# A change to a kernel

A Trainium2 kernel in raw Bass. Each change is traced through the code before it is run; then its result is given, and at the end why.

## The inputs

From the reference program:

~~~python
kernel_name = 'mk_seq_preln_d1_jaxref_r8_d2c7a4'
_drawn_inputs = setup_inputs
def setup_inputs(seed: int=0):
    np.random.seed(seed)
    _w = jnp.asarray
    def _L0_attn_setup():
        import jax, jax.numpy as jnp
        import numpy as np
        key = jax.random.key(seed)
        kx, kt = jax.random.split(key)
        b, n, d = (4, 512, 128)
        x = jax.random.normal(kx, (b, n, d), dtype=jnp.float32)
        t = jax.random.normal(kt, (n, d), dtype=jnp.float32)
        return {'x': x, 't': t}
    _L0_attn_in = _L0_attn_setup()
    def _L0_ffn_setup():
        import jax, jax.numpy as jnp
        import numpy as np
        D = 128
        N_EXP = 8
        TOP_K = 1
        key = jax.random.key(seed)
        ks = jax.random.split(key, 7)
        s = 0.02
        return {'x': jax.random.normal(ks[0], (4, 256, D), jnp.float32), 'gate_w': jax.random.normal(ks[1], (D, N_EXP), jnp.float32) * s, 'gate_b': jnp.zeros((N_EXP,), jnp.float32), 'w1': jax.random.normal(ks[2], (N_EXP, D, 4 * D), jnp.float32) * s, 'b1': jnp.zeros((N_EXP, 4 * D), jnp.float32), 'w2': jax.random.normal(ks[3], (N_EXP, 4 * D, D), jnp.float32) * s, 'b2': jnp.zeros((N_EXP, D), jnp.float32)}
    _L0_ffn_in = _L0_ffn_setup()
    _d = {'L0_attn_x': _L0_attn_in['x'], 'L0_attn_t': _L0_attn_in['t'], 'L0_ffn_gate_w': _L0_ffn_in['gate_w'], 'L0_ffn_gate_b': _L0_ffn_in['gate_b'], 'L0_ffn_w1': _L0_ffn_in['w1'], 'L0_ffn_b1': _L0_ffn_in['b1'], 'L0_ffn_w2': _L0_ffn_in['w2'], 'L0_ffn_b2': _L0_ffn_in['b2']}
    _x0 = _d['L0_attn_x']
    _d['L0_attn_x'] = jax.random.normal(jax.random.fold_in(jax.random.key(seed), 1), (4, 512, 128), dtype=_x0.dtype)
    del _x0
    return _d
def setup_inputs(seed=0):
    import zlib
    import numpy as np
    out = dict(_drawn_inputs(seed))
    spreads = {'L0_ffn_gate_b': (0.0, 0.8), 'L0_ffn_b1': (0.0, 0.8), 'L0_ffn_b2': (0.0, 2.0)}
    factors = {'L0_ffn_gate_w': 8.0, 'L0_ffn_w1': 8.0, 'L0_ffn_w2': 8.0}
    for name, (base, spread) in spreads.items():
        noise = np.random.default_rng([zlib.crc32(name.encode()), seed]).standard_normal(out[name].shape)
        drawn = base * np.exp(spread * noise) if base else spread * noise
        out[name] = jnp.asarray(drawn.astype(out[name].dtype))
    for name, factor in factors.items():
        out[name] = (out[name] * factor).astype(out[name].dtype)
    return out
~~~

## The kernel

This version passes the check below.

~~~python
from contextlib import ExitStack
import concourse.bass as bass
from concourse import mybir
P = 128
ALU = mybir.AluOpType
ACT = mybir.ActivationFunctionType
F32 = mybir.dt.float32
I32 = mybir.dt.int32
U32 = mybir.dt.uint32
AX_X = mybir.AxisListType.X
B, N, D = 4, 512, 128
BLK = 2
S = N // BLK // P
KT = N // 2 // P
G = BLK * B * S
NE = 8
FF = 512
C = FF // P
TILES = G + NE - 1
EPS = 1e-5
ROW = D + 4
RSTD, NMR, WGT, TOK = D, D + 1, D + 2, D + 3
REGION = B * N + P
BLANK = NE * REGION
HG = G // BLK
CH = BLK * S
NOB = 4
WARM = 11
ON_ACT = (2, 3, 4, 4)
ON_ACT2 = 2
M_ID, M_RANK, M_ALT, M_PICK, M_CARRY = 0, P, 2 * P, 2 * P + 2, 2 * P + 2 + NE * B
M_IOTA = M_CARRY + NE * (B + 1)
M_REG = M_IOTA + TILES * NE
M_SEED = M_REG + NE
M_COLS = M_SEED + NE
def build(nc, x, taps, gate_w, gate_b, w1, b1, w2, b2, fwd, inv, misc, tok, out):
    with ExitStack() as ctx:
        def sb(name, shape, dt=F32):
            return ctx.enter_context(nc.sbuf_tensor(name, shape, dt))
        def sem(name):
            return ctx.enter_context(nc.semaphore(name))
        x_sb = sb("x_sb", [P, BLK, B, S, D])
        xn = sb("xn", [P, BLK, S, B, D])
        t_sb = sb("t_sb", [P, BLK, S, D])
        fwd_sb = sb("fwd_sb", [P, S, KT, 2, P])
        inv_sb = sb("inv_sb", [P, KT, 2, S, P])
        misc_sb = sb("misc_sb", [P, M_COLS])
        ones_sb = sb("ones_sb", [P, P])
        tok_sb = sb("tok_sb", [P, G], I32)
        gw_sb = sb("gw_sb", [P, NE])
        gb_sb = sb("gb_sb", [P, NE])
        w1_sb = sb("w1_sb", [P, NE, FF])
        w2_sb = sb("w2_sb", [P, NE, C, D])
        b1_sb = sb("b1_sb", [P, NE, C])
        b2_sb = sb("b2_sb", [P, NE, D])
        st = sb("st", [P, G, 6])
        mv = sb("mv", [P, G, 2])
        var = sb("var", [P, G])
        half = sb("half", [P, G])
        rstd = sb("rstd", [P, G])
        nmr = sb("nmr", [P, G])
        ts = sb("ts", [P, KT, BLK, 2, D])
        k0i = sb("k0i", [P, KT, 2, D])
        t_alt = sb("t_alt", [P, KT, 3, D])
        k1r = sb("k1r", [P, KT, D])
        k1i = sb("k1i", [P, KT, 2, D])
        pr = sb("pr", [P, KT, 3, 2, 2, N])
        ya = sb("ya", [P, KT, BLK, 2, N])
        rows = sb("rows", [P, G, ROW])
        xT = sb("xT", [P, G, P])
        df, ex, sc, pos = (sb(n, [P, CH, NE, B]) for n in ("df", "ex", "sc", "pos"))
        oh = sb("oh", [P, CH + 1, NE, 1 + B])
        cum = sb("cum", [P, CH, NE, 1 + B])
        m8 = sb("m8", [P, CH, 4, B])
        free = sb("free", [P, NE])
        cnt = sb("cnt", [P, NE])
        cnti = sb("cnti", [P, 2, NE], I32)
        ends = sb("ends", [P, 3, NE])
        freei = sb("freei", [P, NE], I32)
        slot = sb("slot", [P, G], U32)
        cmp = sb("cmp", [P, 3, TILES, NE])
        ecnt = sb("ecnt", [P, 2, TILES])
        eidx = sb("eidx", [P, TILES], I32)
        tfirst = sb("tfirst", [P, TILES], I32)
        blank = sb("blank", [P, ROW])
        xs = sb("xs", [P, TILES, ROW])
        xsn = sb("xsn", [P, 4, D])
        xsT = sb("xsT", [P, 4, P])
        wst = sb("wst", [P, 4, C, P])
        hT = sb("hT", [P, 2, C, P])
        yb = sb("yb", [P, 2, D])
        ob = sb("ob", [P, NOB, D])
        ib = sb("ib", [P, NOB, 1], U32)
        warm = sb("warm", [P, 2])
        ps = ctx.enter_context(nc.psum_tensor("ps", [P, 8, 512], F32))
        scratch = nc.dram_tensor("scratch", [BLANK + P, ROW], F32)
        x_in = [[sem(f"x_in{k}{h}") for h in range(2)] for k in range(BLK)]
        t_in, fwd_in, inv_in, misc_in, tok_in = (sem(n) for n in ("t_in", "fwd_in", "inv_in", "misc_in", "tok_in"))
        gate_in, w1_in, w2_in, b1_in, b2_in = (sem(n) for n in ("gate_in", "w1_in", "w2_in", "b1_in", "b2_in"))
        dve_step = sem("dve_step")
        pool_step = sem("pool_step")
        ones_set = sem("ones_set")
        half_set = sem("half_set")
        blank_set, blank_out = sem("blank_set"), sem("blank_out")
        free_row, bn_done, seeded = sem("free_row"), sem("bn_done"), sem("seeded")
        var_done, rstd_done, nmr_done = sem("var_done"), sem("rstd_done"), sem("nmr_done")
        xn_act, xn_dve = sem("xn_act"), sem("xn_dve")
        t_spec, t_copied, k0_done, alt_done, k1_done = (sem(n) for n in ("t_spec", "t_copied", "k0_done", "alt_done", "k1_done"))
        x_spec, prods, y_conv = sem("x_spec"), sem("prods"), sem("y_conv")
        y_spec = [sem(f"y_spec{kt}") for kt in range(KT)]
        sums = sem("sums")
        tok_set = sem("tok_set")
        xt_psum, xt_done, logits = sem("xt_psum"), sem("xt_done"), sem("logits")
        df_done, ex_done, oh_done, cum_done, ranked = (sem(n) for n in ("df_done", "ex_done", "oh_done", "cum_done", "ranked"))
        free_done, blanks_out, tfirst_done = sem("free_done"), sem("blanks_out"), sem("tfirst_done")
        eidx_done, slot_done, rows_out = sem("eidx_done"), sem("slot_done"), sem("rows_out")
        xs_in = [sem(f"xs_in{n}") for n in range(TILES)]
        xsn_done, xsT_psum, xsT_done = sem("xsn_done"), sem("xsT_psum"), sem("xsT_done")
        wst_done, h_psum, h_done = sem("wst_done"), sem("h_psum"), sem("h_done")
        y_psum, yb_done, o_done = sem("y_psum"), sem("yb_done"), sem("o_done")
        o_out = [sem(f"o_out{n}") for n in range(NOB)]
        xng = xn.rearrange("p k s b d -> p (k s b) d")
        ident = misc_sb[:, M_ID:M_ID + P]
        rank_w = misc_sb[:, M_RANK:M_RANK + P]
        alt, nalt = misc_sb[:, M_ALT:M_ALT + 1], misc_sb[:, M_ALT + 1:M_ALT + 2]
        pick = misc_sb[:, M_PICK:M_PICK + NE * B]
        carry = misc_sb[:, M_CARRY:M_IOTA]
        iota = misc_sb[0:1, M_IOTA:M_REG].rearrange("p (t e) -> p t e", e=NE)
        region = misc_sb[:, M_REG:M_SEED]
        seed = misc_sb[:, M_SEED:M_COLS]
        lg_ps = [ps[:, c, 0:NE * B] for c in range(CH)]
        rank_ps = [ps[:, c, NE * B:2 * NE * B] for c in range(CH)]
        free_ps = ps[:, 0, 2 * NE * B:2 * NE * B + NE]
        def x_group(g):
            k, s, b = g // HG, g // B % S, g % B
            return x_sb[:, k, b, s, :]
        def load_groups(n):
            return [n // 2 * HG + s * B + n % 2 * 2 + b for s in range(S) for b in range(2)]
        def x_normalized(eng, n):
            eng.wait_ge(xn_act, sum(ON_ACT[:n]))
            eng.wait_ge(xn_dve, sum(4 - a for a in ON_ACT[:n]))
        def halves(a, k, h):
            return a.rearrange("p (k s h b) -> p k h s b", k=BLK, s=S, h=2)[:, k, h]
        def flat(a):
            return a.rearrange("p e g -> p (e g)")
        def by_group(a):
            return a.rearrange("p e g -> p g e")
        def all_e(a):
            return a.unsqueeze(1).to_broadcast([P, NE, B])
        def blank_tails(eng, experts):
            eng.wait_ge(free_done, 1)
            for e in experts:
                r = eng.value_load(freei[0:1, e:e + 1], min_val=0, max_val=BLANK - P)
                eng.dma_start(scratch[bass.ds(r, P), :], blank[:]).then_inc(blanks_out, 16)
        block = ctx.enter_context(nc.Block())
        @block.sync
        def _(sp):
            xv = x.rearrange("b (k p s) d -> k p b (s d)", k=BLK, s=S)
            def load_x(k, h):
                sp.dma_start(x_sb[:, k, 2 * h:2 * h + 2].rearrange("p b s d -> p b (s d)"),
                             xv[k, :, 2 * h:2 * h + 2, :]).then_inc(x_in[k][h], 16)
            load_x(0, 0)
            sp.dma_start(fwd_sb.rearrange("p a b c d -> p (a b c d)"), fwd).then_inc(fwd_in, 16)
            load_x(0, 1)
            load_x(1, 0)
            load_x(1, 1)
            sp.dma_start(inv_sb.rearrange("p a b c d -> p (a b c d)"), inv).then_inc(inv_in, 16)
            sp.dma_start(tok_sb[:], tok).then_inc(tok_in, 16)
            sp.dma_start(gw_sb[:], gate_w).then_inc(gate_in, 16)
            sp.dma_start(gb_sb[0:1, :], gate_b.partition_broadcast(1)).then_inc(gate_in, 16)
            sp.dma_start(b1_sb[:], b1.rearrange("e (p c) -> p e c", c=C)).then_inc(b1_in, 16)
            sp.dma_start(b2_sb.rearrange("p e d -> p (e d)"),
                          b2.rearrange("e d -> (e d)").partition_broadcast(P)).then_inc(b2_in, 16)
            sp.dma_start(w1_sb[:], w1.rearrange("e d f -> d e f")).then_inc(w1_in, 16)
            sp.dma_start(w2_sb.rearrange("p e c d -> p e (c d)"),
                         w2.rearrange("e (p c) d -> p e (c d)", c=C)).then_inc(w2_in, 16)
            sp.wait_ge(blank_set, 2)
            sp.dma_start(scratch[BLANK:BLANK + P, :], blank[:]).then_inc(blanks_out, 16)
            blank_tails(sp, range(0, NE, 2))
            sp.wait_ge(tfirst_done, 1)
            sp.wait_ge(blanks_out, 16 * (NE + 1))
            sp.wait_ge(rows_out, 16 * G)
            for t in range(TILES):
                r = sp.value_load(tfirst[0:1, t:t + 1], min_val=0, max_val=BLANK)
                sp.dma_start(xs[:, t, :], scratch[bass.ds(r, P), :]).then_inc(xs_in[t], 16)
        @block.scalar
        def _(act):
            act.dma_start(t_sb.rearrange("p k s d -> p k (s d)"),
                          taps.rearrange("(k p s) d -> p k (s d)", k=BLK, s=S)).then_inc(t_in, 16)
            act.dma_start(misc_sb[:], misc).then_inc(misc_in, 16)
            act.wait_ge(half_set, 1)
            nc.scalar.activation(warm[:, 1:2], half[:, 0:1], ACT.Identity)
            def normalize(src, g, scale, bias):
                nc.scalar.activation(xng[:, g, :], src, ACT.Identity, bias=bias, scale=scale).then_inc(xn_act, 1)
            for n in range(2 * BLK):
                act.wait_ge(nmr_done, n + 1)
                for g in load_groups(n)[:ON_ACT[n]]:
                    normalize(x_group(g), g, rstd[:, g:g + 1], nmr[:, g:g + 1])
                if n == 1:
                    for kt in range(KT):
                        act.wait_ge(t_spec, kt + 1)
                        nc.scalar.activation(ts[:, kt].rearrange("p k r d -> p (k r d)"), ps[:, 6 + kt, :],
                                             ACT.Copy).then_inc(t_copied, 1)
                    for kt in range(KT):
                        act.wait_ge(t_copied, kt + 1)
                        nc.scalar.activation(k0i[:, kt, 0, :], ts[:, kt, 0, 1, :], ACT.Copy, scale=-1.0).then_inc(k0_done, 1)
                        nc.scalar.activation(k0i[:, kt, 1, :], ts[:, kt, 0, 1, :], ACT.Copy).then_inc(k0_done, 1)
                    act.wait_ge(misc_in, 16)
                    for kt in range(KT):
                        nc.scalar.activation(t_alt[:, kt, 0:2, :], ts[:, kt, 0], ACT.Copy, scale=alt).then_inc(alt_done, 1)
                        nc.scalar.activation(t_alt[:, kt, 2, :], ts[:, kt, 0, 0, :], ACT.Copy, scale=nalt).then_inc(alt_done, 1)
            def gate_exp(c):
                act.wait_ge(df_done, c + 1)
                nc.scalar.activation(flat(ex[:, c]), flat(df[:, c]), ACT.Exp).then_inc(ex_done, 1)
            act.wait_ge(x_spec, 3 * BLK * KT)
            for c in range(CH):
                act.wait_ge(nmr_done, 2 * BLK + c + 1)
                for g in range(B * c, B * c + ON_ACT2):
                    normalize(rows[:, g, 0:D], g, rows[:, g, RSTD:RSTD + 1], rows[:, g, NMR:NMR + 1])
                act.wait_ge(xt_psum, c + 1)
                nc.scalar.activation(xT[:, B * c:B * c + B, :].rearrange("p g d -> p (g d)"),
                                     ps[:, CH + c % 2, :], ACT.Copy).then_inc(xt_done, 1)
                if c >= 1:
                    gate_exp(c - 1)
            gate_exp(CH - 1)
            act.wait_ge(half_set, 1)
            nc.scalar.activation(warm[:, 0:1], half[:, 0:1], ACT.Gelu)
            act.wait_ge(blank_set, 2)
            blank_tails(act, range(1, NE, 2))
            act.wait_ge(b1_in, 16)
            act.wait_ge(eidx_done, 1)
            def step(t, par):
                e = act.value_load(eidx[0:1, t:t + 1], min_val=0, max_val=NE - 1)
                act.wait_ge(h_psum, t + 1)
                if t >= 2:
                    act.wait_ge(y_psum, t - 1)
                for c in range(C):
                    last = nc.scalar.activation(hT[:, par % 2, c, :], ps[:, 2 + par % 2, c * P:(c + 1) * P], ACT.Gelu,
                                                bias=b1_sb[:, bass.ds(e, 1), c])
                last.then_inc(h_done, 1)
            for t in range(TILES):
                step(t, t % 4)
        @block.gpsimd
        def _(pool):
            nc.gpsimd.memset(ones_sb[:], 1.0).then_inc(ones_set, 1)
            nc.gpsimd.memset(half[:], -0.5).then_inc(half_set, 1)
            nc.gpsimd.memset(blank[:, 0:TOK], 0.0).then_inc(blank_set, 1)
            nc.gpsimd.memset(blank.bitcast(I32)[:, TOK:TOK + 1], B * N).then_inc(blank_set, 1)
            pool.wait_ge(half_set, 1)
            def inv_sqrt(n, r, v, w, mr):
                pool.wait_ge(var_done, n + 1)
                nc.gpsimd.tensor_tensor(r, v, w, ALU.pow).then_inc(rstd_done, 1)
                pool.wait_ge(rstd_done, n + 1)
                nc.gpsimd.tensor_tensor(mr, mr, r, ALU.mult).then_inc(nmr_done, 1)
            for n in range(2 * BLK):
                inv_sqrt(n, *(halves(a, n // 2, n % 2) for a in (rstd, var, half, nmr)))
            for kt in range(KT):
                pool.wait_ge(alt_done, 2 * kt + 2)
                nc.gpsimd.tensor_tensor(k1r[:, kt, :], ts[:, kt, 1, 0, :], t_alt[:, kt, 1, :], ALU.subtract).then_inc(k1_done, 1)
                nc.gpsimd.tensor_tensor(k1i[:, kt, 0, :], t_alt[:, kt, 2, :], ts[:, kt, 1, 1, :], ALU.subtract).then_inc(k1_done, 1)
                nc.gpsimd.tensor_tensor(k1i[:, kt, 1, :], t_alt[:, kt, 0, :], ts[:, kt, 1, 1, :], ALU.add).then_inc(k1_done, 1)
            pool.wait_ge(tok_in, 16)
            nc.gpsimd.tensor_copy(rows.bitcast(I32)[:, :, TOK], tok_sb[:]).then_inc(tok_set, 1)
            for n, (kt, term) in enumerate(((0, 0), (1, 0), (0, 1), (1, 1))):
                pool.wait_ge(prods, n + 1)
                nc.gpsimd.tensor_tensor(ya[:, kt, term], pr[:, kt, term, 0], pr[:, kt, term, 1], ALU.add
                                        ).then_inc(sums if term else y_spec[kt], 1)
            pool.wait_ge(prods, 5)
            nc.gpsimd.tensor_tensor(pr[:, 0, 2, 0], pr[:, 0, 2, 0], pr[:, 0, 2, 1], ALU.add).then_inc(sums, 1)
            pool.wait_ge(sums, 3)
            nc.gpsimd.tensor_tensor(ya[:, 0, 1], ya[:, 0, 1], pr[:, 0, 2, 0], ALU.add).then_inc(y_spec[0], 1)
            def scatter(g):
                nc.gpsimd.indirect_dma_start(
                    out=scratch.ap(), out_offset=bass.IndirectOffsetOnAxis(ap=slot[:, g:g + 1], axis=0),
                    in_=rows[:, g, :], in_offset=None).then_inc(rows_out, 16)
            pool.wait_ge(tok_set, 1)
            for c in range(CH):
                g0, g1 = B * c, B * c + B
                inv_sqrt(2 * BLK + c, rows[:, g0:g1, RSTD], var[:, g0:g1], half[:, g0:g1], rows[:, g0:g1, NMR])
            for g in range(G):
                if g % B == 0:
                    pool.wait_ge(slot_done, g // B + 1)
                scatter(g)
            for t in range(TILES):
                pool.wait_ge(o_done, t + 1)
                nc.gpsimd.indirect_dma_start(
                    out=out, out_offset=bass.IndirectOffsetOnAxis(ap=ib[:, t % NOB, :], axis=0),
                    in_=ob[:, t % NOB, :], in_offset=None, bounds_check=B * N - 1, oob_is_err=False
                ).then_inc(o_out[t % NOB], 16)
            for n in range(NOB):
                pool.wait_ge(o_out[n], 16 * len(range(n, TILES, NOB)))
        @block.vector
        def _(dve):
            done = [0]
            def link(ins):
                done[0] += 1
                ins.then_inc(dve_step, 1)
                dve.wait_ge(dve_step, done[0])
            def bn(groups, src):
                for g in groups:
                    last = nc.vector.bn_stats(st[:, g, :], src(g))
                return last
            def aggregate(groups, pick, mr):
                for g in groups:
                    last = nc.vector.bn_aggr(mv[:, g, :], st[:, g, :])
                link(last)
                nc.vector.tensor_scalar(mr, pick(mv[:, :, 0]), -1.0, None, ALU.mult)
                nc.vector.tensor_scalar(pick(var), pick(mv[:, :, 1]), EPS, None, ALU.add).then_inc(var_done, 1)
            def normalize(g, src, r):
                nc.vector.tensor_scalar(xng[:, g, :], src, mv[:, g, 0:1], r, ALU.subtract, ALU.mult).then_inc(xn_dve, 1)
            def stats_x(n):
                dve.wait_ge(x_in[n // 2][n % 2], 16)
                link(bn(load_groups(n), x_group))
                def pick(a):
                    return halves(a, n // 2, n % 2)
                aggregate(load_groups(n), pick, pick(nmr))
            def normalize_x(n):
                dve.wait_ge(rstd_done, n + 1)
                for g in load_groups(n)[ON_ACT[n]:]:
                    normalize(g, x_group(g), rstd[:, g:g + 1])
            stats_x(0)
            normalize_x(0)
            stats_x(1)
            stats_x(2)
            normalize_x(1)
            stats_x(3)
            def times(kt, term, b0=0, b1=B):
                if term == 2:
                    spec = ps[:, 4 + 2 * kt:6 + 2 * kt, :]
                else:
                    spec = ps[:, b0 + kt, :].rearrange("p (r n) -> p r n", r=2)
                spec = spec.rearrange("p r (b d) -> p r b d", d=D)
                re = k1r[:, kt] if term == 1 else ts[:, kt, 0, 0, :]
                im = k1i[:, kt] if term == 1 else k0i[:, kt]
                to = pr[:, kt, term, :, :, b0 * D:b1 * D].rearrange("p n r (b d) -> p n r b d", d=D)
                nc.vector.tensor_tensor(to[:, 0], spec, re.unsqueeze(1).unsqueeze(1).to_broadcast([P, 2, b1 - b0, D]), ALU.mult)
                return nc.vector.tensor_tensor(to[:, 1], spec[:, ::-1], im.unsqueeze(2).to_broadcast([P, 2, b1 - b0, D]),
                                               ALU.mult)
            dve.wait_ge(k0_done, 2 * KT)
            for h in range(2):
                for kt in range(KT):
                    dve.wait_ge(x_spec, 4 * h + 2 * kt + 2)
                    last = times(kt, 0, 2 * h, 2 * h + 2)
                    if h:
                        last.then_inc(prods, 1)
            dve.wait_ge(k1_done, 3 * KT)
            for kt in range(KT):
                times(kt, 1, 0, 2)
                times(kt, 1, 2, 4).then_inc(prods, 1)
            for kt in range(KT):
                dve.wait_ge(x_spec, 10 + 2 * kt)
                times(kt, 2).then_inc(prods, 1)
            dve.wait_ge(prods, 6)
            link(nc.vector.tensor_tensor(pr[:, 1, 2, 0], pr[:, 1, 2, 0], pr[:, 1, 2, 1], ALU.add))
            dve.wait_ge(sums, 2)
            nc.vector.tensor_tensor(ya[:, 1, 1], ya[:, 1, 1], pr[:, 1, 2, 0], ALU.add).then_inc(y_spec[1], 1)
            nc.vector.tensor_copy(oh[:, 0, :, 0], seed).then_inc(seeded, 1)
            def make_x1(c):
                k, s = c // S, c % S
                dve.wait_ge(y_conv, c + 1)
                link(nc.vector.tensor_tensor(rows[:, B * c:B * c + B, 0:D], x_sb[:, k, :, s, :],
                                             ps[:, c, :].rearrange("p (b d) -> p b d", d=D), ALU.add))
                bn(range(B * c, B * c + B), lambda g: rows[:, g, 0:D]).then_inc(bn_done, 1)
            def stats_x1(c):
                g0 = B * c
                dve.wait_ge(bn_done, c + 1)
                aggregate(range(g0, g0 + B), lambda a: a[:, g0:g0 + B], rows[:, g0:g0 + B, NMR])
            def normalize_x1(c):
                dve.wait_ge(rstd_done, 2 * BLK + c + 1)
                for g in range(B * c + ON_ACT2, B * c + B):
                    normalize(g, rows[:, g, 0:D], rows[:, g, RSTD:RSTD + 1])
            def choose(c):
                lg_v = lg_ps[c].rearrange("p (e g) -> p e g", g=B)
                dve.wait_ge(logits, c + 1)
                link(nc.vector.tensor_reduce(m8[:, c, 0], by_group(lg_v), AX_X, ALU.max))
                nc.vector.tensor_tensor(df[:, c], lg_v, all_e(m8[:, c, 0]), ALU.subtract).then_inc(df_done, 1)
                dve.wait_ge(df_done, c + 1)
                link(nc.vector.scalar_tensor_tensor(flat(sc[:, c]), flat(df[:, c]), 0.0, pick, ALU.is_ge, ALU.mult))
                link(nc.vector.tensor_reduce(m8[:, c, 1], by_group(sc[:, c]), AX_X, ALU.max))
                nc.vector.tensor_tensor(oh[:, c, :, 1:], sc[:, c], all_e(m8[:, c, 1]), ALU.is_equal).then_inc(oh_done, 1)
                dve.wait_ge(oh_done, c + 1)
                dve.wait_ge(seeded, c + 1)
                nc.vector.tensor_tensor_scan(flat(cum[:, c]), carry, flat(oh[:, c]), 0.0, ALU.mult, ALU.add).then_inc(cum_done, 1)
                dve.wait_ge(cum_done, c + 1)
                nc.vector.tensor_copy(oh[:, c + 1, :, 0], cum[:, c, :, B]).then_inc(seeded, 1)
            def weigh(c):
                dve.wait_ge(ex_done, c + 1)
                link(nc.vector.tensor_reduce(m8[:, c, 2], by_group(ex[:, c]), AX_X, ALU.add))
                nc.vector.reciprocal(rows[:, B * c:B * c + B, WGT], m8[:, c, 2])
            def place(c):
                dve.wait_ge(ranked, c + 1)
                link(nc.vector.tensor_tensor(pos[:, c], rank_ps[c].rearrange("p (e g) -> p e g", g=B), oh[:, c, :, 1:], ALU.mult))
                link(nc.vector.tensor_reduce(m8[:, c, 3], by_group(pos[:, c]), AX_X, ALU.add))
                nc.vector.tensor_copy(slot[:, B * c:B * c + B], m8[:, c, 3]).then_inc(slot_done, 1)
            make_x1(0)
            stats_x1(0)
            make_x1(1)
            normalize_x1(0)
            stats_x1(1)
            make_x1(2)
            normalize_x1(1)
            stats_x1(2)
            make_x1(3)
            stats_x1(3)
            choose(0)
            normalize_x1(2)
            weigh(0)
            place(0)
            choose(1)
            normalize_x1(3)
            weigh(1)
            place(1)
            choose(2)
            weigh(2)
            place(2)
            choose(3)
            weigh(3)
            place(3)
            dve.wait_ge(free_row, 1)
            link(nc.vector.tensor_copy(free[0:1, :], free_ps[0:1, :]))
            nc.vector.tensor_copy(freei[0:1, :], free[0:1, :]).then_inc(free_done, 1)
            link(nc.vector.tensor_tensor(cnt[0:1, :], free[0:1, :], region[0:1, :], ALU.subtract))
            link(nc.vector.tensor_scalar(cnti[0:1, 0], cnt[0:1, :], float(P - 1), None, ALU.add))
            link(nc.vector.tensor_scalar(cnti[0:1, 1], cnti[0:1, 0], 7, None, ALU.logical_shift_right))
            link(nc.vector.tensor_tensor_scan(ends[0:1, 0], ones_sb[0:1, 0:NE], cnti[0:1, 1], 0.0, ALU.mult, ALU.add))
            link(nc.vector.tensor_tensor(ends[0:1, 1], ends[0:1, 0], cnti[0:1, 1], ALU.subtract))
            def per_tile(a):
                return a.unsqueeze(1).to_broadcast([1, TILES, NE])
            nc.vector.tensor_tensor(cmp[0:1, 0], per_tile(ends[0:1, 0]), iota, ALU.is_le)
            nc.vector.tensor_tensor(cmp[0:1, 1], per_tile(ends[0:1, 1]), iota, ALU.is_le)
            link(nc.vector.tensor_tensor(cmp[0:1, 2], iota, per_tile(ends[0:1, 1]), ALU.subtract))
            nc.vector.tensor_reduce(ecnt[0:1, 0], cmp[0:1, 0], AX_X, ALU.add)
            nc.vector.tensor_tensor(cmp[0:1, 1], cmp[0:1, 1], cmp[0:1, 0], ALU.subtract)
            link(nc.vector.scalar_tensor_tensor(cmp[0:1, 2], cmp[0:1, 2], float(P), per_tile(region[0:1, :]),
                                                ALU.mult, ALU.add))
            link(nc.vector.scalar_tensor_tensor(cmp[0:1, 2], cmp[0:1, 2], float(-BLANK), cmp[0:1, 1], ALU.add, ALU.mult))
            nc.vector.tensor_scalar(eidx[0:1, :], ecnt[0:1, 0], float(NE - 1), None, ALU.min).then_inc(eidx_done, 1)
            link(nc.vector.tensor_reduce(ecnt[0:1, 1], cmp[0:1, 2], AX_X, ALU.add))
            nc.vector.tensor_scalar(tfirst[0:1, :], ecnt[0:1, 1], float(BLANK), None, ALU.add).then_inc(tfirst_done, 1)
            dve.wait_ge(eidx_done, 1)
            dve.wait_ge(w1_in, 16)
            dve.wait_ge(b2_in, 16)
            expert = {}
            def finish(t, par):
                e = expert.pop(t)
                dve.wait_ge(y_psum, t + 1)
                nc.vector.tensor_tensor(yb[:, par % 2, :].unsqueeze(1), ps[:, 4 + par % 2, 0:D].unsqueeze(1),
                                        b2_sb[:, bass.ds(e, 1), :], ALU.add).then_inc(yb_done, 1)
                if t >= NOB:
                    dve.wait_ge(o_out[par], (t - par) * (16 // NOB))
                nc.vector.tensor_copy(ib[:, par, :], xs.bitcast(U32)[:, t, TOK:TOK + 1])
                dve.wait_ge(yb_done, t + 1)
                nc.vector.scalar_tensor_tensor(ob[:, par, :], yb[:, par % 2, :], xs[:, t, WGT:WGT + 1], xs[:, t, 0:D],
                                               ALU.mult, ALU.add).then_inc(o_done, 1)
            def step(t, par):
                if 0 <= t + 2 < TILES:
                    u = t + 2
                    e = expert[u] = dve.value_load(eidx[0:1, u:u + 1], min_val=0, max_val=NE - 1)
                    if u >= 4:
                        dve.wait_ge(h_psum, u - 3)
                    nc.vector.tensor_copy(wst[:, (par + 2) % 4], w1_sb[:, bass.ds(e, 1), :].rearrange("p e (q c) -> p (e c) q", c=C)
                                          ).then_inc(wst_done, 1)
                if t + 3 < TILES:
                    u = t + 3
                    dve.wait_ge(xs_in[u], 16)
                    if u >= 4:
                        dve.wait_ge(xsT_psum, u - 3)
                    nc.vector.tensor_scalar(xsn[:, u % 4, :], xs[:, u, 0:D], xs[:, u, RSTD:RSTD + 1], xs[:, u, NMR:NMR + 1],
                                            ALU.mult, ALU.add).then_inc(xsn_done, 1)
                if 0 <= t + 2 < TILES:
                    dve.wait_ge(xsT_psum, t + 3)
                    nc.vector.tensor_copy(xsT[:, (par + 2) % 4, :], ps[:, par % 2, 0:P]).then_inc(xsT_done, 1)
                if t >= 1:
                    finish(t - 1, (par - 1) % 4)
            for t in range(-3, TILES + 1):
                step(t, t % 4)
        @block.tensor
        def _(pe):
            def transform(dst, kt, ri, rhs):
                for s in range(S):
                    last = nc.tensor.matmul(dst, fwd_sb[:, s, kt, ri, :], rhs[s], start=(s == 0), stop=(s == S - 1))
                return last
            pe.wait_ge(ones_set, 1)
            for _ in range(WARM):
                nc.tensor.matmul(ps[:, 0, 0:P], ones_sb[:], ones_sb[:], start=True, stop=True)
            pe.wait_ge(fwd_in, 16)
            pe.wait_ge(t_in, 16)
            for kt in range(KT):
                for k in range(BLK):
                    for ri in range(2):
                        q = (2 * k + ri) * D
                        last = transform(ps[:, 6 + kt, q:q + D], kt, ri, [t_sb[:, k, s, :] for s in range(S)])
                last.then_inc(t_spec, 1)
            for k, b0, b1 in ((0, 0, 2), (0, 2, 4), (1, 0, 4)):
                x_normalized(pe, 2 * k + b1 // 2)
                for kt in range(KT):
                    for ri in range(2):
                        if k:
                            to = ps[:, 4 + 2 * kt + ri, :]
                        else:
                            to = ps[:, b0 + kt, ri * 2 * D:(ri + 1) * 2 * D]
                        if k and kt:
                            pe.wait_ge(t_copied, ri + 1)
                        transform(to, kt, ri, [xn[:, k, s, b0:b1, :] for s in range(S)]
                                  ).then_inc(x_spec, 1)
            pe.wait_ge(inv_in, 16)
            pe.wait_ge(prods, 4)
            for k in range(BLK):
                for s in range(S):
                    for n, kt in enumerate(reversed(range(KT)) if k else range(KT)):
                        pe.wait_ge(y_spec[kt], k + 1)
                        for ri in range(2):
                            last = nc.tensor.matmul(ps[:, S * k + s, :], inv_sb[:, kt, ri, s, :], ya[:, kt, k, ri, :],
                                                    start=(n == 0 and ri == 0), stop=(n == KT - 1 and ri == 1))
                    last.then_inc(y_conv, 1)
            pe.wait_ge(misc_in, 16)
            pe.wait_ge(gate_in, 32)
            pe.wait_ge(ones_set, 1)
            pe.wait_ge(prods, 6)
            def transposes(c):
                pe.wait_ge(xn_act, sum(ON_ACT) + ON_ACT2 * (c + 1))
                pe.wait_ge(xn_dve, G - sum(ON_ACT) + (B - ON_ACT2) * (c + 1))
                if c >= 2:
                    pe.wait_ge(xt_done, c - 1)
                for b in range(B):
                    last = nc.tensor.transpose(ps[:, CH + c % 2, b * P:(b + 1) * P], xng[:, B * c + b, :], ident)
                last.then_inc(xt_psum, 1)
            def gate_logits(c):
                lg_v = lg_ps[c].rearrange("p (e g) -> p g e", g=B)
                nc.tensor.matmul(lg_v, ones_sb[0:1, :], gb_sb[0:1, :].unsqueeze(1).to_broadcast([1, B, NE]),
                                 start=True, stop=False)
                pe.wait_ge(xt_done, c + 1)
                for b in range(B):
                    last = nc.tensor.matmul(lg_v[:, b, :], xT[:, B * c + b, :], gw_sb[:], start=False, stop=(b == B - 1))
                last.then_inc(logits, 1)
            def ranks(c):
                rank_v = rank_ps[c].rearrange("p (e g) -> p e g", g=B)
                pe.wait_ge(oh_done, c + 1)
                nc.tensor.matmul(rank_v, rank_w, oh[:, c, :, 1:], start=True, stop=False)
                pe.wait_ge(cum_done, c + 1)
                nc.tensor.matmul(rank_v, ones_sb[:], cum[:, c, :, 1:], start=False, stop=True).then_inc(ranked, 1)
            transposes(0)
            gate_logits(0)
            for c in range(1, CH):
                transposes(c)
                ranks(c - 1)
                gate_logits(c)
            ranks(CH - 1)
            nc.tensor.matmul(free_ps, ones_sb[:], cum[:, CH - 1, :, B], start=True, stop=True).then_inc(free_row, 1)
            pe.wait_ge(w2_in, 16)
            pe.wait_ge(eidx_done, 1)
            pe.wait_ge(free_done, 1)
            def step(t, par):
                if t + 2 < TILES:
                    u = t + 2
                    pe.wait_ge(xsn_done, u + 1)
                    if u >= 2:
                        pe.wait_ge(xsT_done, u - 1)
                    nc.tensor.transpose(ps[:, par % 2, 0:P], xsn[:, (par + 2) % 4, :], ident).then_inc(xsT_psum, 1)
                if 0 <= t + 1 < TILES:
                    u = t + 1
                    pe.wait_ge(xsT_done, u + 1)
                    pe.wait_ge(wst_done, u + 1)
                    if u >= 2:
                        pe.wait_ge(h_done, u - 1)
                    for c in range(C):
                        last = nc.tensor.matmul(ps[:, 3 - par % 2, c * P:(c + 1) * P], wst[:, (par + 1) % 4, c, :],
                                                xsT[:, (par + 1) % 4, :], start=True, stop=True)
                    last.then_inc(h_psum, 1)
                if t >= 0:
                    e = pe.value_load(eidx[0:1, t:t + 1], min_val=0, max_val=NE - 1)
                    pe.wait_ge(h_done, t + 1)
                    if t >= 2:
                        pe.wait_ge(yb_done, t - 1)
                    for c in range(C):
                        last = nc.tensor.matmul(ps[:, 4 + par % 2, 0:D], hT[:, par % 2, c, :], w2_sb[:, bass.ds(e, 1), c, :],
                                                start=(c == 0), stop=(c == C - 1))
                    last.then_inc(y_psum, 1)
            for t in range(-2, TILES):
                step(t, t % 4)
_INS = ['L0_attn_x', 'L0_attn_t', 'L0_ffn_gate_w', 'L0_ffn_gate_b', 'L0_ffn_w1', 'L0_ffn_b1', 'L0_ffn_w2', 'L0_ffn_b2']
def _constants(np):
    L = 2 * N // BLK
    k = np.arange(L // 2)
    n = np.arange(N // BLK)
    th = 2 * np.pi * np.outer(n, k + 0.5) / L
    f = np.stack([np.cos(th), -np.sin(th)], 1)
    fwd = f.reshape(P, S, 2, KT, P).transpose(0, 1, 3, 2, 4)
    inv = (f * (2.0 / L)).reshape(P, S, 2, KT, P).transpose(4, 3, 2, 1, 0)
    misc = np.zeros((P, M_COLS))
    misc[:, M_ID:M_ID + P] = np.eye(P)
    misc[:, M_RANK:M_RANK + P] = np.triu(np.ones((P, P)), 1) - 1
    misc[:, M_ALT] = 1 - 2 * (np.arange(P) % 2)
    misc[:, M_ALT + 1] = -misc[:, M_ALT]
    misc[:, M_PICK:M_CARRY] = np.repeat(np.arange(NE, 0, -1), B)
    misc[:, M_CARRY:M_IOTA] = np.tile(np.arange(B + 1) > 0, NE)
    misc[:, M_IOTA:M_REG] = np.repeat(np.arange(TILES), NE)
    misc[:, M_REG:M_SEED] = np.arange(NE) * REGION
    misc[:, M_SEED:] = np.arange(NE) * (REGION // P)
    kk, ss, bb = np.meshgrid(np.arange(BLK), np.arange(S), np.arange(B), indexing="ij")
    tok = (bb * N + kk * (N // BLK) + ss).reshape(1, G) + S * np.arange(P)[:, None]
    return (fwd.reshape(P, -1).astype(np.float32), inv.reshape(P, -1).astype(np.float32),
            misc.astype(np.float32), tok.astype(np.int32))
def kernel(**inputs):
    import numpy as _np
    import concourse.bacc as _bacc
    from concourse import mybir as _mybir
    from concourse.bass_utils import run_bass_kernel_spmd as _run
    nc = _bacc.Bacc("TRN2", target_bir_lowering=False, num_devices=1)
    arrays, args = {}, []
    named = [(n, _np.ascontiguousarray(inputs[n])) for n in _INS]
    named += list(zip(("fwd", "inv", "misc", "tok"), map(_np.ascontiguousarray, _constants(_np))))
    for name, a in named:
        arrays[f"in_{name}_dram"] = a
        args.append(nc.dram_tensor(f"in_{name}_dram", a.shape, _mybir.dt.from_np(a.dtype), kind="ExternalInput").ap())
    out = nc.dram_tensor("out_0_dram", (B * N, D), _mybir.dt.float32, kind="ExternalOutput").ap()
    build(nc, *args, out)
    r = _run(nc, [arrays], core_ids=[0])
    return r.results[0]["out_0_dram"].reshape(B, N, D)
~~~

## The check

Each version is built for the chip and then run in the instruction-level simulator with its race detector on. The run must end, and the outputs must be finite and agree with the reference within bounds. A version can fail by a data race, a semaphore race, a deadlock, NaN or inf, wrong values, a read of memory that it has not written, or a refusal by the build. The simulator fills memory that was never written with NaN and refuses most reads of bytes that still belong to an earlier tile. The race detector takes semaphore waits and drains, with what follows from them, as order. Queue order serves between TensorE's matmuls and transposes, except in the row-tile case below; on another engine it does not order a compute instruction's write after an earlier compute instruction's read, whatever the distance. It also counts as data races, when nothing orders them, two engines on one PSUM bank and 32-partition quadrant, reads included; two matmuls from different row tiles of one tiling mode into one bank and quadrant; and two Pool instructions in which different Q7 cores both read or both write the same 16 partitions, the cores being counted from each operand's start partition. A wait on an engine's compute instruction covers its earlier compute instructions. Most reads of SBUF or PSUM bytes last written under another tensor's name are refused, padding included.

## Change 1, to the kernel above

~~~diff
--- before.py
+++ after.py
@@ -217,11 +217,11 @@
                 act.wait_ge(nmr_done, 2 * BLK + c + 1)
                 for g in range(B * c, B * c + ON_ACT2):
                     normalize(rows[:, g, 0:D], g, rows[:, g, RSTD:RSTD + 1], rows[:, g, NMR:NMR + 1])
+                if c >= 1:
+                    gate_exp(c - 1)
                 act.wait_ge(xt_psum, c + 1)
                 nc.scalar.activation(xT[:, B * c:B * c + B, :].rearrange("p g d -> p (g d)"),
                                      ps[:, CH + c % 2, :], ACT.Copy).then_inc(xt_done, 1)
-                if c >= 1:
-                    gate_exp(c - 1)
             gate_exp(CH - 1)
             act.wait_ge(half_set, 1)
             nc.scalar.activation(warm[:, 0:1], half[:, 0:1], ACT.Gelu)
@@ -267,16 +267,19 @@
                                         ).then_inc(sums if term else y_spec[kt], 1)
             pool.wait_ge(prods, 5)
             nc.gpsimd.tensor_tensor(pr[:, 0, 2, 0], pr[:, 0, 2, 0], pr[:, 0, 2, 1], ALU.add).then_inc(sums, 1)
-            pool.wait_ge(sums, 3)
-            nc.gpsimd.tensor_tensor(ya[:, 0, 1], ya[:, 0, 1], pr[:, 0, 2, 0], ALU.add).then_inc(y_spec[0], 1)
             def scatter(g):
                 nc.gpsimd.indirect_dma_start(
                     out=scratch.ap(), out_offset=bass.IndirectOffsetOnAxis(ap=slot[:, g:g + 1], axis=0),
                     in_=rows[:, g, :], in_offset=None).then_inc(rows_out, 16)
             pool.wait_ge(tok_set, 1)
-            for c in range(CH):
+            def inv_sqrt_x1(c):
                 g0, g1 = B * c, B * c + B
                 inv_sqrt(2 * BLK + c, rows[:, g0:g1, RSTD], var[:, g0:g1], half[:, g0:g1], rows[:, g0:g1, NMR])
+            inv_sqrt_x1(0)
+            pool.wait_ge(sums, 3)
+            nc.gpsimd.tensor_tensor(ya[:, 0, 1], ya[:, 0, 1], pr[:, 0, 2, 0], ALU.add).then_inc(y_spec[0], 1)
+            for c in range(1, CH):
+                inv_sqrt_x1(c)
             for g in range(G):
                 if g % B == 0:
                     pool.wait_ge(slot_done, g // B + 1)
@@ -350,11 +353,11 @@
             for kt in range(KT):
                 dve.wait_ge(x_spec, 10 + 2 * kt)
                 times(kt, 2).then_inc(prods, 1)
-            dve.wait_ge(prods, 6)
-            link(nc.vector.tensor_tensor(pr[:, 1, 2, 0], pr[:, 1, 2, 0], pr[:, 1, 2, 1], ALU.add))
-            dve.wait_ge(sums, 2)
-            nc.vector.tensor_tensor(ya[:, 1, 1], ya[:, 1, 1], pr[:, 1, 2, 0], ALU.add).then_inc(y_spec[1], 1)
-            nc.vector.tensor_copy(oh[:, 0, :, 0], seed).then_inc(seeded, 1)
+            def last_spectrum():
+                dve.wait_ge(prods, 6)
+                link(nc.vector.tensor_tensor(pr[:, 1, 2, 0], pr[:, 1, 2, 0], pr[:, 1, 2, 1], ALU.add))
+                dve.wait_ge(sums, 2)
+                nc.vector.tensor_tensor(ya[:, 1, 1], ya[:, 1, 1], pr[:, 1, 2, 0], ALU.add).then_inc(y_spec[1], 1)
             def make_x1(c):
                 k, s = c // S, c % S
                 dve.wait_ge(y_conv, c + 1)
@@ -392,25 +395,27 @@
                 link(nc.vector.tensor_tensor(pos[:, c], rank_ps[c].rearrange("p (e g) -> p e g", g=B), oh[:, c, :, 1:], ALU.mult))
                 link(nc.vector.tensor_reduce(m8[:, c, 3], by_group(pos[:, c]), AX_X, ALU.add))
                 nc.vector.tensor_copy(slot[:, B * c:B * c + B], m8[:, c, 3]).then_inc(slot_done, 1)
+            nc.vector.tensor_copy(oh[:, 0, :, 0], seed).then_inc(seeded, 1)
             make_x1(0)
             stats_x1(0)
+            last_spectrum()
+            normalize_x1(0)
             make_x1(1)
-            normalize_x1(0)
             stats_x1(1)
+            choose(0)
+            normalize_x1(1)
+            weigh(0)
             make_x1(2)
-            normalize_x1(1)
             stats_x1(2)
+            place(0)
+            choose(1)
+            normalize_x1(2)
+            weigh(1)
             make_x1(3)
             stats_x1(3)
-            choose(0)
-            normalize_x1(2)
-            weigh(0)
-            place(0)
-            choose(1)
-            normalize_x1(3)
-            weigh(1)
             place(1)
             choose(2)
+            normalize_x1(3)
             weigh(2)
             place(2)
             choose(3)
@@ -503,20 +508,17 @@
                             pe.wait_ge(t_copied, ri + 1)
                         transform(to, kt, ri, [xn[:, k, s, b0:b1, :] for s in range(S)]
                                   ).then_inc(x_spec, 1)
+            def inverse(c, n):
+                k, s = c // S, c % S
+                kt = 1 - n if k else n
+                pe.wait_ge(y_spec[kt], k + 1)
+                for ri in range(2):
+                    last = nc.tensor.matmul(ps[:, c, :], inv_sb[:, kt, ri, s, :], ya[:, kt, k, ri, :],
+                                            start=(n == 0 and ri == 0), stop=(n == 1 and ri == 1))
+                if n == 1:
+                    last.then_inc(y_conv, 1)
             pe.wait_ge(inv_in, 16)
             pe.wait_ge(prods, 4)
-            for k in range(BLK):
-                for s in range(S):
-                    for n, kt in enumerate(reversed(range(KT)) if k else range(KT)):
-                        pe.wait_ge(y_spec[kt], k + 1)
-                        for ri in range(2):
-                            last = nc.tensor.matmul(ps[:, S * k + s, :], inv_sb[:, kt, ri, s, :], ya[:, kt, k, ri, :],
-                                                    start=(n == 0 and ri == 0), stop=(n == KT - 1 and ri == 1))
-                    last.then_inc(y_conv, 1)
-            pe.wait_ge(misc_in, 16)
-            pe.wait_ge(gate_in, 32)
-            pe.wait_ge(ones_set, 1)
-            pe.wait_ge(prods, 6)
             def transposes(c):
                 pe.wait_ge(xn_act, sum(ON_ACT) + ON_ACT2 * (c + 1))
                 pe.wait_ge(xn_dve, G - sum(ON_ACT) + (B - ON_ACT2) * (c + 1))
@@ -533,19 +535,42 @@
                 for b in range(B):
                     last = nc.tensor.matmul(lg_v[:, b, :], xT[:, B * c + b, :], gw_sb[:], start=False, stop=(b == B - 1))
                 last.then_inc(logits, 1)
+            def keep_warm(n):
+                for _ in range(n):
+                    nc.tensor.matmul(ps[:, 7, 0:P], ones_sb[:], ones_sb[:], start=True, stop=True)
             def ranks(c):
                 rank_v = rank_ps[c].rearrange("p (e g) -> p e g", g=B)
                 pe.wait_ge(oh_done, c + 1)
                 nc.tensor.matmul(rank_v, rank_w, oh[:, c, :, 1:], start=True, stop=False)
                 pe.wait_ge(cum_done, c + 1)
                 nc.tensor.matmul(rank_v, ones_sb[:], cum[:, c, :, 1:], start=False, stop=True).then_inc(ranked, 1)
+            inverse(0, 0)
+            inverse(0, 1)
+            inverse(1, 0)
+            inverse(1, 1)
+            pe.wait_ge(misc_in, 16)
+            pe.wait_ge(gate_in, 32)
+            pe.wait_ge(prods, 6)
             transposes(0)
+            inverse(2, 0)
             gate_logits(0)
-            for c in range(1, CH):
-                transposes(c)
-                ranks(c - 1)
-                gate_logits(c)
-            ranks(CH - 1)
+            inverse(2, 1)
+            inverse(3, 0)
+            ranks(0)
+            inverse(3, 1)
+            transposes(1)
+            keep_warm(2)
+            gate_logits(1)
+            transposes(2)
+            keep_warm(2)
+            ranks(1)
+            gate_logits(2)
+            transposes(3)
+            keep_warm(2)
+            ranks(2)
+            gate_logits(3)
+            keep_warm(3)
+            ranks(3)
             nc.tensor.matmul(free_ps, ones_sb[:], cum[:, CH - 1, :, B], start=True, stop=True).then_inc(free_row, 1)
             pe.wait_ge(w2_in, 16)
             pe.wait_ge(eidx_done, 1)
~~~

### Trace

1. Hunks in order.
 - ACT: `gate_exp(c - 1)` moves ahead of the `xt_psum` wait and the xT copy (df, ex, `ex_done`).
 - Pool: the `ya[:, 0, 1]` add moves behind `inv_sqrt_x1(0)`; touches `sums`, `y_spec[0]`, `var_done`, `rstd_done`, `nmr_done`.
 - DVE: the tail of the second spectrum becomes `last_spectrum()`, and the seed copy stands alone before `make_x1(0)`.
 - DVE: new order of make, stats, normalize, choose, weigh and place.
 - PE: the loop over k and s becomes `inverse(c, n)`; one `ones_set` wait goes.
 - PE: `keep_warm` writes bank 7, and the schedule is interleaved over banks 0-5.

2. Does `inverse` compute the same sums? The old k=0 order was kt 0, 1; the new one has `kt = 1 - n if k else n`, so 0, 1. For k=1 the old order was 1, 0; the new one gives 1, 0. The target is `ps[:, c, :]` with c = S*k + s, `start` falls on the first of four matmuls and `stop` on the last. `y_conv` rises once per c, in order 0, 1, 2, 3. Same values.

3. Groups in banks 2 and 3 now stay open while others run. Between `inverse(2, 0)` and `inverse(2, 1)` only bank 0 is written by `gate_logits(0)`. Between `inverse(3, 0)` and `inverse(3, 1)` only bank 0 by `ranks(0)`. The Trainium skill's PSUM page says `first_mm` clears bits of the bank holding the output alone, so neither partial sum loses its bits.

4. Semaphore order on `y_spec[1]`: Pool makes it 1 at n=1, DVE makes it 2. DVE first passes `dve.wait_ge(sums, 2)`, and Pool's second `sums` increment (n=3) comes after its n=1 add, so the two increments are ordered. `y_spec[0]` is all Pool's: 1 at n=0, 2 after `pool.wait_ge(sums, 3)`, which still directly precedes the ya add. PE asks for 1 in c = 0, 1 and for 2 in c = 2, 3.

5. First trips, for deadlock. PE runs inverse 0 and 1 on `y_spec` >= 1, giving y_conv 2, then `transposes(0)` needs xn_act 13+2=15 and xn_dve 3+2=5. DVE runs make_x1(0) and stats_x1(0): var_done 5. Pool waits for exactly 5 and gives rstd_done 5 and nmr_done 5; ACT adds two to xn_act. DVE's `last_spectrum` needs prods 6 (own, earlier) and sums 2 (Pool, ahead of inv_sqrt_x1(0)). Then normalize_x1(0) brings xn_dve to 5. `inverse(2, 0)` needs y_spec[1] 2, already issued by DVE. `gate_logits(0)` needs xt_done 1; ACT at c=0 has no gate_exp in front. `inverse(2, 1)` needs y_spec[0] 2, which Pool issues before asking for var_done 6. This stretch moves.

6. c=1: ACT waits nmr_done 6, which needs var_done 6 from stats_x1(1), placed before `choose(0)`. Then gate_exp(0) waits df_done 1; choose(0) needs logits 1, already supplied. PE's `ranks(0)` waits oh_done 1 and cum_done 1, both inside choose(0). DVE normalize_x1(1) needs rstd_done 6, weigh(0) needs ex_done 1, and ACT supplies it before blocking on xt_psum 2. PE `transposes(1)` needs xn_act 17 and xn_dve 7, both supplied without it. make_x1(2) needs y_conv 3, ahead of ranks(0) on PE.

7. Middle, c=2: stats_x1(2) gives var_done 7. place(0) needs ranked 1. choose(1) needs logits 2, which needs xt_done 2, the ACT copy behind gate_exp(0). ACT then normalizes c=2 and passes gate_exp(1) on df_done 2. normalize_x1(2) takes xn_dve to 9; PE's transposes(2) asks 19 and 9, plus xt_done 1. weigh(1) needs ex_done 2, issued before ACT blocks on xt_psum 3. No cycle.

8. Last, c=3: make_x1(3) needs y_conv 4, ahead of transposes(1) on PE. place(1) needs ranked 2, choose(2) logits 3; PE issues both before transposes(3), which asks xn_act 21, xn_dve 11 and xt_done 2. normalize_x1(3) follows choose(2) and reaches 11. ranks(2), gate_logits(3) and ranks(3) meet weigh(2), place(2), choose(3), weigh(3), place(3) in order; the closing `gate_exp(CH - 1)` needs df_done 4 from choose(3). The schedule terminates.

9. Bank conflicts on 0-3. Does `gate_logits(c)` start in bank c while DVE reads it in make_x1(c)? It writes before its xt_done wait, but follows transposes(c), whose xn_dve wait covers normalize_x1(c), issued after make_x1(c)'s linked read. Does `ranks(c)` meet choose(c)'s logits reads? Both reads precede `oh_done`, since df_done is waited on in between. place(0) reads bank 0 while PE is on 1, 2, 4, 5, 7; the next write there is `free_ps`, after oh_done 4, and place(0) precedes choose(3). Inverse writes to banks 0-3 follow prods 4, the end of the term 0 and 1 reads.

10. Banks 4, 5 and 7. `pe.wait_ge(prods, 6)` still precedes transposes(0), so the term 2 reads of banks 4-7 are over before any transpose or `keep_warm`. Bank 7's ACT copy was covered by t_copied 2 before x_spec wrote it. Reuse of bank 4 at c=2 waits xt_done 1, bank 5 at c=3 waits xt_done 2. Nobody reads bank 7 afterwards, and the FFN loop uses banks 0-5. The warm matmuls are full 128-row fp32 into 128 columns, on queue order behind other PE writes.

11. Removed and moved waits. `ones_set` was already waited on before the WARM loop. misc_in and gate_in stay ahead of ident and gw_sb. Is `seed` loaded when DVE copies it? DVE passed `k1_done` 6, Pool passed `alt_done`, and ACT waited `misc_in` 16 before those. It is loaded, and `seeded` 1 comes before choose(0).

12. Write-after-read pairs under the new order. DVE and ACT overwrite xn groups: DVE passed x_spec 12 in `times(1, 2)`, ACT waits 12. var for groups 8-15 was read by Pool earlier, covered through nmr_done 4, ACT, PE, x_spec. st, mv, m8, df, sc, ex, oh and cum are indexed by group or c, so moving chunks about creates no shared slot. The `done` counter in `link` grows at call time, so `last_spectrum` numbers correctly.

13. Scatter data. weigh(c) still precedes place(c) for every c, so slot_done covers WGT. RSTD and NMR are covered because choose(c) waits for logits, behind xt_done, behind ACT's nmr_done wait. The Pool operands all start at partition 0, so the cores keep their own partitions across the reordered ya add.

14. No fault came out. The riskiest new accesses are the warm matmuls into bank 7 and the open group in bank 2 across bank 0's logits; `pe.wait_ge(prods, 6)` closes the first, the per-bank clearing the second. The new ACT wait on df_done is met by choose(c-1), which never needs xt_psum c+1's copy. The forecast is a pass.

Verdict before the run: it passes the check (chance of passing: 93 in 100).

### Result

The version passed the check.

## Why change 1 passed

A near version deadlocked:

~~~text
DeadlockException: Deadlock detected!
simulate(): machine quiescent with 68 timeline(s) still parked — deadlock:
  core 0 I-1528: parked on SemWait { wait: SyncWait { sync_type: semaphore, id: 123, ant_name: Some("var_done"), wait_mode: sem_ge_imm, wait_value: Some(7), wait_reg: None }, receive_overhead_ns: 35 }
  core 0 I-1825: parked on SemWait { wait: SyncWait { sync_type: semaphore, id: 144, ant_name: Some("ex_done"), wait_mode: sem_ge_imm, wait_value: Some(1), wait_reg: None }, receive_overhead_ns: 7 }
[cut]
~~~

From that version to this one:

~~~diff
--- before.py
+++ after.py
@@ -218,9 +218,9 @@
                 for g in range(B * c, B * c + ON_ACT2):
                     normalize(rows[:, g, 0:D], g, rows[:, g, RSTD:RSTD + 1], rows[:, g, NMR:NMR + 1])
+                if c >= 1:
+                    gate_exp(c - 1)
                 act.wait_ge(xt_psum, c + 1)
                 nc.scalar.activation(xT[:, B * c:B * c + B, :].rearrange("p g d -> p (g d)"),
                                      ps[:, CH + c % 2, :], ACT.Copy).then_inc(xt_done, 1)
-                if c >= 1:
-                    gate_exp(c - 1)
             gate_exp(CH - 1)
             act.wait_ge(half_set, 1)
@@ -404,6 +404,6 @@
             stats_x1(1)
             choose(0)
+            normalize_x1(1)
             weigh(0)
-            normalize_x1(1)
             make_x1(2)
             stats_x1(2)
~~~

The easiest break is the ring between ACT, DVE and PE at chunk 1. PE's `transposes(1)` needs `xn_dve` at 3+4 = 7, and the last two of those increments are `normalize_x1(1)` on DVE. DVE's `weigh(0)` needs `ex_done` 1, which ACT's `gate_exp(0)` gives.

In the near version ACT stands at `act.wait_ge(xt_psum, c + 1)` with c = 1, ahead of `gate_exp(0)`, while DVE runs `weigh(0)` before `normalize_x1(1)`. ACT waits for PE, PE for DVE, and DVE for ACT. The message shows the wait for `ex_done` 1, which is `weigh(0)`. It also shows `var_done` 7, which is Pool's `inv_sqrt_x1(2)`, starved because DVE never reaches `stats_x1(2)`. The ACT and PE waits are cut from the message, so those two links come from the code.

The passing version cuts the ring twice. `gate_exp(c - 1)` precedes the `xt_psum` wait, and `normalize_x1(1)` precedes `weigh(0)`. By the code either edit alone opens this ring (not run). For chunks 2 and 3 `normalize_x1(c)` already precedes `weigh(c - 1)` in both versions. The deciding rule comes from the code: each engine meets its waits in program order, so a signal must not stand behind a wait that depends on it.

On a chip. No chip run of this version is shown, and a pass in the simulator leaves that open.

The trace in hindsight. The forecast was right. Step 6 decided it: "weigh(0) needs ex_done 1, and ACT supplies it before blocking on xt_psum 2", together with `normalize_x1(1)` reaching `xn_dve` 7 first. Steps 7 and 8 carry this on for the later chunks.

Step 9 is false in "place(0) reads bank 0 while PE is on 1, 2, 4, 5, 7". Until `normalize_x1(2)`, which follows `place(0)`, PE stops at `transposes(2)`. After `ranked` 1 it can only write bank 3 (`inverse(3, 1)`), 5, 7 and 1. Bank 0 is still untouched, so the conclusion stands.

Step 14 ranks bank 7 and the open group in bank 2 as riskiest; the near run points to the wait ring instead. The pass settles, for the simulator, the doubts over open groups and warm matmuls.

To carry over. When chunks are interleaved across engines with in-order waits, check for each chunk that a signal another engine needs is issued before its producer's next wait on that engine's later work, as with `gate_exp(c - 1)` against `xt_psum` c + 1.
